# A change to a kernel

A Trainium2 kernel in Tile. Each change is traced through the code before it is run; then its result is given, and at the end why.

## The inputs

From the reference program:

~~~python
kernel_name = 'mk_decoder_postln_d4_seqx_r4_3a42c5'
~~~

The reference program's inputs, by name, type and shape:

~~~text
x: float32 [2, 1024, 256]
ctx_768: float32 [2, 154, 192]
mask_BxS2_bk0: bool [2, 154]
L0_attn_keys: float32 [4, 512, 256]
L0_attn_values: float32 [4, 512, 256]
L0_attn_attn_mask: bool [4, 512]
L0_attn_mu_r: float32 [256]
L0_attn_mu_k: float32 [256]
L0_attn_mu_v: float32 [256]
L0_attn_mu_g: float32 [256]
L0_attn_mu_a: float32 [256]
L0_attn_mu_d: float32 [256]
L0_attn_dA: float32 [256, 64]
L0_attn_dB: float32 [64, 256]
L0_attn_db: float32 [256]
L0_attn_aA: float32 [256, 64]
L0_attn_aB: float32 [64, 256]
L0_attn_ab: float32 [256]
L0_attn_gA: float32 [256, 64]
L0_attn_gB: float32 [64, 256]
L0_attn_rW1: float32 [256, 307]
L0_attn_rb1: float32 [307]
L0_attn_rW2: float32 [307, 256]
L0_attn_rb2: float32 [256]
L0_attn_kW1: float32 [256, 307]
L0_attn_kb1: float32 [307]
L0_attn_kW2: float32 [307, 256]
L0_attn_kb2: float32 [256]
L0_attn_vW1: float32 [256, 307]
L0_attn_vb1: float32 [307]
L0_attn_vW2: float32 [307, 256]
L0_attn_vb2: float32 [256]
L0_attn_oW1: float32 [256, 307]
L0_attn_ob1: float32 [307]
L0_attn_oW2: float32 [307, 256]
L0_attn_ob2: float32 [256]
L0_attn_rem_mult: float32 [256]
L0_attn_iclr_mix: float32 [256]
L0_attn_bonus_mult: float32 [256]
L0_attn_ln_g: float32 [256]
L0_attn_ln_b: float32 [256]
L0_xattn_wq: float32 [256, 256]
L0_xattn_bq: float32 [256]
L0_xattn_wk: float32 [192, 256]
L0_xattn_bk: float32 [256]
L0_xattn_wv: float32 [192, 256]
L0_xattn_bv: float32 [256]
L0_xattn_wo: float32 [256, 256]
L0_xattn_bo: float32 [256]
L0_ffn_rms_weight: float32 [256]
L0_ffn_gate_w: float32 [8, 256]
L0_ffn_w1: float32 [8, 896, 256]
L0_ffn_w2: float32 [8, 256, 896]
L0_ffn_w3: float32 [8, 896, 256]
L1_attn_Wq: float32 [256, 256]
L1_attn_Wkv: float32 [256, 512]
L1_attn_q_g: float32 [16]
L1_attn_q_b: float32 [16]
L1_attn_k_g: float32 [16]
L1_attn_k_b: float32 [16]
L1_attn_Wwin: float32 [256, 32]
L1_attn_bwin: float32 [32]
L1_attn_Wout: float32 [256, 256]
L1_xattn_Wq: float32 [256, 256]
L1_xattn_bq: float32 [256]
L1_xattn_Wk: float32 [192, 256]
L1_xattn_bk: float32 [256]
L1_xattn_Wv: float32 [192, 256]
L1_xattn_bv: float32 [256]
L1_xattn_Wo: float32 [256, 256]
L1_xattn_bo: float32 [256]
L1_ffn_w1: float32 [1024, 256]
L1_ffn_b1: float32 [1024]
L1_ffn_w2: float32 [256, 1024]
L1_ffn_b2: float32 [256]
L2_attn_q_w: float32 [256, 256]
L2_attn_kv_w: float32 [32, 256]
L2_attn_proj_w: float32 [256, 256]
L2_attn_proj_b: float32 [256]
L2_xattn_Wq: float32 [256, 256]
L2_xattn_bq: float32 [256]
L2_xattn_Wk: float32 [192, 256]
L2_xattn_bk: float32 [256]
L2_xattn_Wv: float32 [192, 256]
L2_xattn_bv: float32 [256]
L2_ffn_rW1: float32 [256, 1024]
L2_ffn_rb1: float32 [1024]
L2_ffn_rW2: float32 [1024, 1024]
L2_ffn_rb2: float32 [1024]
L2_ffn_rW3: float32 [1024, 8]
L2_ffn_rb3: float32 [8]
L2_ffn_eW1: float32 [8, 256, 1024]
L2_ffn_eb1: float32 [8, 1024]
L2_ffn_eW2: float32 [8, 1024, 256]
L2_ffn_eb2: float32 [8, 256]
L3_attn_Wq: float32 [256, 256]
L3_attn_Wkv: float32 [128, 256]
L3_attn_Wproj: float32 [256, 256]
L3_xattn_ln_x_g: float32 [192]
L3_xattn_ln_x_b: float32 [192]
L3_xattn_ln_l_g: float32 [256]
L3_xattn_ln_l_b: float32 [256]
L3_xattn_qn_g: float32 [64]
L3_xattn_kn_g: float32 [64]
L3_xattn_Wq: float32 [256, 256]
L3_xattn_Wkv: float32 [512, 192]
L3_xattn_Wlkv: float32 [512, 256]
L3_xattn_Wo: float32 [256, 256]
L3_xattn_bo: float32 [256]
L3_ffn_W1: float32 [1024, 256]
L3_ffn_b1: float32 [1024]
L3_ffn_W2: float32 [256, 1024]
L3_ffn_b2: float32 [256]
~~~

## The kernel

This version passes the check below. Parts that the changes do not touch are left out, as marked.

~~~python
from contextlib import ExitStack
import numpy as np
import concourse.bass as bass
import concourse.tile as tile
from concourse import mybir
from concourse._compat import with_exitstack
F = mybir.dt.float32
BF = mybir.dt.bfloat16
U8 = mybir.dt.uint8
I32 = mybir.dt.int32
AF = mybir.ActivationFunctionType
ALU = mybir.AluOpType
AX = mybir.AxisListType
B, S, D = 2, 1024, 256
T = B * S
NT = T // 128
TPB = S // 128
SK, DC = 154, 192
KH = SK // 2
H, HD = 16, 16
NCH = -(-H * SK // 128)
E0 = 307
NE = 8
# ... lines 24 to 62 left out
def _constants():
    p = np.arange(128)[:, None]
    f = np.arange(128)[None, :]
    one = np.ones((128, 128), bool)
    row = np.arange(NCH)[None, :] * 128 + p
# ... lines 68 to 90 left out
    same = p // 32 == f // 32
# ... lines 92 to 146 left out
class Decoder:
    def __init__(self, ctx, tc, ins, out):
        self.tc, self.nc, self.ins, self.out = tc, tc.nc, ins, out
        nc = tc.nc
        self.per = ctx.enter_context(tc.tile_pool(name="persist", bufs=1))
        self.wp = ctx.enter_context(tc.tile_pool(name="weights", bufs=2))
        self.sp = ctx.enter_context(tc.tile_pool(name="small", bufs=4))
        self.psum_cx = None
        self.psum(4, 2, 2)
        per = self.per
# ... lines 157 to 169 left out
        self.ident = self.k("ident")
        self.ones_row = self.k("ones")[0:1, :]
        self.flip = 0
    def k(self, name):
        w = dict(_CONST)[name]
        return self.cst[:, CST[name]:CST[name] + w]
# ... lines 176 to 178 left out
    def pa(self):
        return self.psa.tile([128, 512], F, name="pa")
    def pt(self):
        return self.pst.tile([128, 512], F, name="pt")
    def po(self):
        return self.pso.tile([128, 512], F, name="po")
    def copy(self, dst, src):
        self.flip ^= 1
        if self.flip:
            self.nc.scalar.copy(dst, src)
        else:
            self.nc.vector.tensor_copy(dst, src)
# ... lines 191 to 194 left out
    def row_pair(self, row, m=128):
        return (self.ones_row[:, :m], row)
    def slot(self):
        return [self.wp.tile([128, SLOT], F, name="w"), 0]
    def load(self, slot, src, p=128):
        K, N = src.shape
        full, rest = divmod(K, p)
        c = full + (1 if rest else 0)
        t, o = slot
        v = t[:, o:o + c * N].rearrange("q (c n) -> q c n", c=c)
        slot[1] = o + c * N
        assert slot[1] <= SLOT
        self.nc.sync.dma_start(v[:p, :full], src[:full * p].rearrange("(c q) n -> q c n", q=p))
        if rest:
            self.nc.sync.dma_start(v[:rest, full], src[full * p:])
# ... lines 210 to 223 left out
    def transpose_pair(self, src):
        ps = self.pt()
        for c in range(2):
            self.nc.tensor.transpose(ps[:, c * 128:(c + 1) * 128], src[:, c * 128:(c + 1) * 128], self.ident)
        return ps[:, 0:256].rearrange("p (c t) -> p c t", c=2)
    def make_xT(self):
        for i in range(NT):
            self.copy(self.xT[:, :, i * 128:(i + 1) * 128], self.transpose_pair(self.x[:, i]))
    def xt(self, c, i):
        return self.xT[:, c, i * 128:(i + 1) * 128]
    def features(self, dst, w, func, bias, src=None, kp=128, n=T, step=512):
        src = self.xT if src is None else src
        for t0 in range(0, n, step):
            t1 = min(n, t0 + step)
            for m in range(2):
                ps = self.pa()
                self.mm(ps[:, :t1 - t0], [(w[:kp, c, m * 128:(m + 1) * 128], src[:kp, c, t0:t1]) for c in range(2)])
                if bias is None:
                    self.copy(dst[:, m, t0:t1], ps[:, :t1 - t0])
# ... lines 243 to 259 left out
    def post_norm(self):
        nc = self.nc
        r = self.sp.tile([128, NT], F, name="rs")
# ... lines 263 to 265 left out
    def load_l0_attn(self):
# ... lines 267 to 272 left out
        for m in "da":
            w[m + "A"] = self.load(s, i[f"L0a_{m}A"])
# ... lines 275 to 283 left out
        return w
    EC = ((0, 128), (128, 128), (256, E0 - 256))
    def hidden(self, h, w1, b1, src, n):
        for m, (o, e) in enumerate(self.EC):
            ps = self.pa()
            self.mm(ps[:e, :n], [(w1[:, c, o:o + e], src[:, c]) for c in range(2)])
            self.nc.scalar.activation(h[:e, m], ps[:e, :n], AF.Gelu, bias=self.col(b1, m, e))
    def l0_attn(self, w, after_loads):
        nc, tc = self.nc, self.tc
        with ExitStack() as cx:
            dram = cx.enter_context(tc.tile_pool(name="l0dram", bufs=1, space=bass.MemoryType.DRAM))
# ... lines 295 to 300 stand in the diff
                pairs = [self.l0_pairs(p, scr, dram, *bh, k, ld) for bh in blocks]
                invert = [self.l0_invert(kept, scr, dram, *bh, ld) for bh in blocks]
                self.weave(inputs[0])
                self.weave(inputs[1], (pairs[0], 1))
                self.weave(inputs[2], (pairs[1], 1), (invert[0], 3))
                self.weave(inputs[3], (pairs[2], 1), (invert[1], 3))
                self.weave(pairs[3], (invert[2], 3), end=False)
            after_loads()
            self.l0_scan(w, scr, cx, k, invert[2:])
    def mixed(self, dst, mu, src):
        for c in range(2):
            self.nc.vector.tensor_scalar(dst[:, c], src[:, c], self.col(mu, c), None, ALU.add)
    def l0_inputs(self, w, p, scr, dram, b, half, kept):
        nc = self.nc
        N, C = 512, self.CK
        t0 = b * S + half * N
        src = self.xT[:, :, t0:t0 + N]
        fx, nv, rk, bt = (kept[n] for n in ("fx", "nv", "rk", "bt"))
        one = lambda n: fx[:, n:n + 1]
        big = lambda name: p.tile([128, 2, N], F, name=name)
        for i in range(t0 // 128, (t0 + N) // 128):
            self.copy(self.xT[:, :, i * 128:(i + 1) * 128], self.transpose_pair(self.x[:, i]))
        def up(i, m):
            h = p.tile([128, 3, N], F, name="h", bufs=2)
            for k, (o, e) in enumerate(self.EC):
                ps = self.pa()
                self.mm(ps[:e], [(w[m + "W1"][:, c, o:o + e], src[:, c]) for c in range(2)])
                nc.scalar.activation(h[:e, k], ps[:e], AF.Gelu, bias=fx[:e, 3 * i + k:3 * i + k + 1])
            return h
        def down(m, h, c):
            ps = self.pa()
            self.mm(ps, [(w[m + "W2"][:e, k, c * 128:(c + 1) * 128], h[:e, k]) for k, (_, e) in enumerate(self.EC)])
            return ps
        h = up(0, "k")
        yield True
        low = p.tile([64, N], F, name="low_a")
        for i, (m, t) in enumerate((("a", low), ("d", kept["low"]))):
            ps = self.pa()
            self.mm(ps[:64], [(w[m + "A"][:, c], src[:, c]) for c in range(2)])
            nc.vector.tensor_scalar(t[:64], ps[:64], fx[:64, 9 + i:10 + i], None, ALU.add)
        yield True
# ... lines 342 to 348 left out
        yield True
        dk = p.tile([128, 4, D], F, name="dk")
        for q in range(2):
            ps = self.pa()
            for a in range(2):
                tt = 2 * q + a
                nc.tensor.matmul(ps[:, a * D:(a + 1) * D], kept["low"][:, tt * 128:(tt + 1) * 128], w["dB"][:65, 0], start=True, stop=True)
# ... lines 356 to 363 left out
        for tt in range(4):
            for c in range(2):
                o = tt * 16 + c * 8
                nc.tensor.matmul(ps[:, o:o + 8], sq[:, c, tt * 128:(tt + 1) * 128], self.k("hmask"), start=True, stop=True)
# ... lines 368 to 371 left out
        yield True
        h = up(1, "v")
        yield True
        pt = self.pt()
        for tt in range(4):
            nc.tensor.transpose(pt[:16, tt * 128:(tt + 1) * 128], rn[:, tt * 16:(tt + 1) * 16], self.ident)
        rT = p.tile([16, N], F, name="rT")
        nc.scalar.copy(rT, pt[:16])
# ... lines 380 to 383 left out
        yield True
        for c in range(2):
            ps = self.pa()
            self.mm(ps, [(kept["spread"][:, c * 128:(c + 1) * 128], rT)])
# ... lines 388 to 390 left out
        for c in range(2):
            sums = []
            for kind in ("own", "ahead"):
                ps = self.pa()
                for tt in range(4):
                    nc.tensor.matmul(ps[:, tt * 128:(tt + 1) * 128], dk[:, tt, c * 128:(c + 1) * 128], kept[kind], start=True, stop=True)
                sums.append(ps)
# ... lines 398 to 402 left out
        yield True
        h = up(2, "r")
        yield True
# ... lines 406 to 409 left out
        chunked = lambda a: a.rearrange("p c (n t) -> p c n t", t=C)
        nc.vector.tensor_tensor(bt, ik, prev, ALU.mult)
        for c in range(2):
            nc.vector.tensor_tensor(nv[:, c, :, 0], chunked(kn)[:, c], chunked(inv)[:, c], ALU.mult)
            nc.vector.tensor_tensor(nv[:, c, :, 1], chunked(v)[:, c], chunked(inv)[:, c], ALU.mult)
            nc.scalar.activation(iclr[:, c], iclr[:, c], AF.Identity, bias=one(14 + c), scale=self.col("L0_attn_iclr_mix", c))
            nc.vector.tensor_tensor(rk[:, c, :, 1], chunked(iclr)[:, c], chunked(k)[:, c], ALU.mult)
        yield True
        rr, bon = big("sq"), big("kn")
        for c in range(2):
            nc.vector.tensor_tensor(chunked(rr)[:, c], chunked(r)[:, c], rk[:, c, :, 1], ALU.mult)
        for c in range(2):
            ps = self.pa()
# ... lines 423 to 435 stand in the diff
        nc = self.nc
        st = p.tile([128, B, 6], F, name="yst", bufs=1)
        mv = p.tile([128, B, 2], F, name="ymv", bufs=1)
        rs = p.tile([128, B], F, name="yrs", bufs=1)
        for b in range(B):
            nc.vector.bn_stats(st[:, b], y[:, b])
            nc.vector.bn_aggr(mv[:, b], st[:, b])
        self.rstd(rs, mv[:, :, 1], self.eps6)
        for b in range(B):
            nc.vector.tensor_scalar(y[:, b], y[:, b], mv[:, b, 0:1], rs[:, b:b + 1], ALU.subtract, ALU.mult)
        yield True
        z = p.tile([128, 2, B, 128], F, name="zo", bufs=1)
        pz = self.pt()
        for c in range(2):
            for b in range(B):
                o = (c * B + b) * 128
                nc.tensor.transpose(pz[:, o:o + 128], y[:, b, c * 128:(c + 1) * 128], self.ident)
# ... lines 453 to 455 left out
        yield True
# ... lines 457 to 461 left out
        yield True
# ... lines 463 to 468 left out
        yield True
        h = p.tile([128, 3, 256], F, name="ho", bufs=1)
        self.hidden(h, w["oW1"], "L0_attn_ob1", z, 256)
        yield True
        for b in range(B):
            ps = self.pa()
            self.mm(ps[:, :D], [(h[:e, k, b * 128:(b + 1) * 128], w["oW2"][:e, k]) for k, (_, e) in enumerate(self.EC)]
                    + [self.row_pair(w["ob2"])])
            self.residual(b * TPB + s, ps[:, :D])
# ... lines 478 to 491 left out
    def masked_heads(self, dst, src, n):
        sh = [128, 8, n]
        self.nc.gpsimd.tensor_tensor(dst, src.unsqueeze(1).to_broadcast(sh),
                                     self.k("hmask").unsqueeze(2).to_broadcast(sh), ALU.mult)
    def xattn(self, w, after_loads, layer, clip):
# ... lines 497 to 499 left out
        with ExitStack() as cx:
            dram = cx.enter_context(tc.tile_pool(name="xadram", bufs=1, space=bass.MemoryType.DRAM))
            p1 = cx.enter_context(tc.tile_pool(name="xa1", bufs=1))
            p = cx.enter_context(tc.tile_pool(name="xa", bufs=2))
            kx, vb = self.xattn_keys(w, layer, p1, p, dram)
# ... lines 505 to 511 left out
            for i in range(NT):
                b = i // TPB
                e = p.tile([128, H, SK], F, name="e")
                mx = p.tile([128, H], F, name="mx")
                for c in range(2):
                    for h0, n in ((0, 3), (3, 3), (6, 2)):
# ... lines 518 to 520 left out
                        g = slice(c * 8 + h0, c * 8 + h0 + n)
                        sub = nc.vector
                        if clip is not None:
                            nc.vector.tensor_scalar(e[:, g], s3, clip, -clip, ALU.min, ALU.max)
                            s3, sub = e[:, g], nc.gpsimd
                        nc.vector.tensor_reduce(mx[:, g], s3, AX.X, ALU.max)
                        sub.tensor_tensor(e[:, g], s3, mx[:, g].unsqueeze(2).to_broadcast([128, n, SK]), ALU.subtract)
                    g = slice(c * 8, c * 8 + 8)
                    nc.scalar.activation(e[:, g], e[:, g], AF.Exp, scale=0.25)
                eT = p.tile([128, NCH, 128], F, name="eT")
                flat = e.rearrange("p h k -> p (h k)")
                for k0 in range(0, NCH, 4):
                    ps = self.pt()
                    for k in range(k0, k0 + 4):
                        r = chunks[k][2]
                        nc.tensor.transpose(ps[:r, (k - k0) * 128:(k - k0 + 1) * 128], flat[:, k * 128:k * 128 + r], self.ident)
# ... lines 537 to 542 left out
                for k, (h0, n, r) in enumerate(chunks):
                    if k == 0:
                        dst, src = av[:, :H * 17], vz[:, b].rearrange("p h d -> p (h d)")
                    else:
                        dst, src = av[:, h0 * 17:(h0 + n) * 17], vb[:r, b, k, 0:n].rearrange("p a d -> p (a d)")
                    nc.tensor.matmul(dst, eT[:r, k], src, start=(k == 0), stop=(k == NCH - 1))
                self.attend_out(p, i, av, w["o"], w["bo"])
    def normalise(self, p, av, heads=H, hd=HD):
# ... lines 551 to 558 left out
    def attend_out(self, p, i, av, wo, bo, heads=H, hd=HD):
# ... lines 560 to 604 left out
    IF = 896
# ... lines 606 to 608 left out
    def l0_ffn(self, w, after_loads):
        nc, tc = self.nc, self.tc
        NB, NC = self.NB, self.IF // 128
        with ExitStack() as cx:
            dram = cx.enter_context(tc.tile_pool(name="f0dram", bufs=1, space=bass.MemoryType.DRAM))
# ... lines 614 to 634 left out
            with tc.tile_pool(name="f0b", bufs=1) as pb:
# ... lines 636 to 645 left out
            at = lambda a, j: bass.IndirectOffsetOnAxis(ap=idx[:, a, j:j + 1], axis=0)
            with tc.tile_pool(name="f0w", bufs=4) as pw:
# ... lines 648 to 654 left out
                def turn(j):
                    xgT = p.tile([128, 2, 128], F, name="xgT")
                    ps = self.transpose_pair(ready[j][1])
                    for c in range(2):
                        nc.vector.tensor_scalar(xgT[:, c], ps[:, c], self.col("L0_ffn_rms_weight", c), None, ALU.mult)
                    ready[j] += (xgT,)
                def up(j):
                    wt, _, xgT = ready[j]
                    half = self.IF * 2
# ... lines 664 to 705 left out
    def l1_attn(self, w, after_loads):
        nc, tc = self.nc, self.tc
        after_loads()
        W = 17
        PADS = S + W - 1
        G = 4
        with ExitStack() as cx:
            dram = cx.enter_context(tc.tile_pool(name="w1dram", bufs=1, space=bass.MemoryType.DRAM))
# ... lines 714 to 718 left out
            with tc.tile_pool(name="w1z", bufs=1) as p:
# ... lines 720 to 727 left out
            with tc.tile_pool(name="w1b", bufs=2) as p, tc.tile_pool(name="w1c", bufs=1) as pb:
# ... lines 729 to 731 left out
                for g in range(NT // G):
                    for i in range(g * G, g * G + G):
                        self.copy(self.xT[:, :, i * 128:(i + 1) * 128], self.transpose_pair(self.x[:, i]))
                    for i in range(g * G, g * G + G):
# ... lines 736 to 740 left out
                        flat = qk[:, i].rearrange("p a d -> p (a d)")
# ... lines 742 to 746 left out
                        heads = flat.rearrange("p (a d h) -> p a d h", a=2, h=H)
# ... lines 748 to 757 left out
                    for i in range(g * G, g * G + G):
                        b, r = divmod(i, TPB)
                        heads = qk[:, i].rearrange("p a (d h) -> p a d h", h=H)
                        nc.vector.tensor_tensor(heads, heads, var[:, i].unsqueeze(2).to_broadcast([128, 2, HD, H]), ALU.mult)
                        for a in range(2):
                            s3 = qk[:, i, a].rearrange("p (d h) -> p d h", h=H)
                            row = lambda t: w[t][:, a * HD:(a + 1) * HD].unsqueeze(2).to_broadcast([128, HD, H])
# ... lines 765 to 776 left out
            with tc.tile_pool(name="w1d", bufs=2) as p:
                wins = {}
                def window(i, n, t):
                    b, r = divmod(i, TPB)
                    win = p.tile([128, W, D], F, name="win_" + n)
                    src = bass.AP(tensor=t[b].tensor, offset=t[b].offset + r * 128 * D, ap=[[D, 128], [1, W * D]])
# ... lines 783 to 840 left out
        nc.vector.tensor_reduce(r, w, AX.X, ALU.add, apply_absolute_value=True)
# ... lines 842 to 868 left out
    def l1_ffn(self, w, after_loads):
# ... lines 870 to 872 left out
        with ExitStack() as cx:
# ... lines 874 to 885 left out
            for g in range(4):
# ... lines 887 to 908 left out
                for k in range(4):
# ... lines 910 to 914 left out
                    for m in range(2):
                        pt = self.pt()
# ... lines 917 to 930 left out
    def l2_attn(self, w, after_loads):
# ... lines 932 to 934 left out
        W = 64
        with ExitStack() as cx:
# ... lines 937 to 956 left out
            for i in range(NT):
# ... lines 958 to 960 left out
                for c in range(2):
# ... lines 962 to 971 left out
                    pt = self.pt()
# ... lines 973 to 986 left out
    def l2_xattn(self, w, after_loads):
# ... lines 988 to 990 left out
        with ExitStack() as cx:
# ... lines 992 to 1005 left out
            for i in range(NT):
# ... lines 1007 to 1016 left out
                pt = self.pt()
# ... lines 1018 to 1042 left out
    def l2_ffn(self, w, after_loads):
# ... lines 1044 to 1047 left out
        with ExitStack() as cx:
            dram = cx.enter_context(tc.tile_pool(name="m0", bufs=1, space=bass.MemoryType.DRAM))
# ... lines 1050 to 1059 left out
            with tc.tile_pool(name="m2", bufs=1) as p:
# ... lines 1061 to 1080 left out
            with tc.tile_pool(name="m3", bufs=1) as p:
# ... lines 1082 to 1086 left out
            at = lambda a, j, n: bass.IndirectOffsetOnAxis(ap=idx[:n, a, j:j + 1], axis=0)
            def fetch(e):
                got = []
# ... lines 1090 to 1094 left out
            got = fetch(0)
            for e in range(NE):
# ... lines 1097 to 1102 left out
                for k, (o, n) in enumerate(parts):
                    pt = self.pt()
# ... lines 1105 to 1107 left out
                if e + 1 < NE:
                    got = fetch(e + 1)
# ... lines 1110 to 1125 left out
    def l3_attn(self, w, after_loads):
# ... lines 1127 to 1129 left out
        NH = 20
        with ExitStack() as cx:
# ... lines 1132 to 1138 left out
            for i in range(NT):
# ... lines 1140 to 1155 left out
                half = [128, NH, 8]
# ... lines 1157 to 1166 left out
            for i in range(NT):
# ... lines 1168 to 1172 left out
                src = [(kx, i, "own")] + ([(old, i - 1, "prev")] if r else [])
# ... lines 1174 to 1205 left out
    def l3_xattn(self, w, after_loads):
# ... lines 1207 to 1209 left out
        NH, HW = 4, 64
        NK = SK + S
        with ExitStack() as cx:
# ... lines 1213 to 1228 left out
            for n in range(4):
                nc.vector.tensor_scalar(ctx[:, n], ctx[:, n], mv[:, n, 0:1], rs[:, n:n + 1], ALU.subtract, ALU.mult)
                pt = self.pt()
# ... lines 1232 to 1257 left out
            for b in range(B):
# ... lines 1259 to 1262 left out
                for n in range(10):
                    if n < 2:
                        rows, k0 = KH, n * KH
                        o = b * SK + k0
                        pairs = [(cT[:, c, o:o + KH], w["Wkv"][:96, c]) for c in range(2)]
                    else:
                        rows, k0 = 128, SK + (n - 2) * 128
                        pairs = [(self.xt(c, b * TPB + n - 2), w["Wlkv"][:, c]) for c in range(2)]
# ... lines 1271 to 1274 left out
                    pt = self.pt()
# ... lines 1276 to 1294 left out
    def l3_ffn(self, w, after_loads):
# ... lines 1296 to 1298 left out
        with tc.tile_pool(name="t1", bufs=2) as p:
# ... lines 1300 to 1311 left out
    NB = 2 * NT + NE - 1
# ... lines 1313 to 1317 left out
    def running_count(self, p, cnt, groups):
        nc = self.nc
        flat = lambda a: a.rearrange("p n e -> p (n e)")
        sh = [128, NT, NE]
        tot, place, before = p.tile(sh, F, name="tot"), p.tile(sh, F, name="place"), p.tile(sh, F, name="before")
# ... lines 1323 to 1335 left out
    def l0_blocks(self, p, h1, h2):
# ... lines 1337 to 1340 left out
        place, before, tot = self.running_count(p, cnt, 1)
        n, nb, end = (p.tile([128, NE], F, name=a) for a in ("n", "nb", "end"))
# ... lines 1343 to 1368 left out
    def pair_rows(self, p, pb, pr, NB):
# ... lines 1370 to 1377 left out
        two = lambda a: a.rearrange("p c n -> p (c n)").unsqueeze(2)
# ... lines 1379 to 1382 left out
        G = 8
# ... lines 1384 to 1391 left out
        row, t = p.tile([128, NB], F, name="row"), p.tile([128, NB], F, name="rowt")
# ... lines 1393 to 1402 left out
    def add_pairs(self, yd, m1, m2):
        nc = self.nc
        with self.tc.tile_pool(name="pairs", bufs=2) as py:
# ... lines 1406 to 1418 left out
    def psum(self, a, t, o):
        self.psum_close()
        cx = self.psum_cx = ExitStack()
        PS = bass.MemoryType.PSUM
        self.psa, self.pst, self.pso = [cx.enter_context(self.tc.tile_pool(name=n, bufs=b, space=PS))
                                        for n, b in (("psa", a), ("pst", t), ("pso", o))]
# ... lines 1425 to 1428 left out
    def l3_xattn_tile(self, p, i, b, qT, kT, kc, v, mrow, w):
        nc = self.nc
        HW, NK = 64, SK + S
        tok = slice(i * 128, (i + 1) * 128)
        half = [slice(0, HW), slice(HW, 128)]
        oT = p.tile([128, 2, 128], F, name="oT")
        for c in range(2):
            wide = {}
# ... lines 1437 to 1465 left out
            at = {}
            jobs = [(n, a) for n in range(2) for a in range(2)] + [(n, a) for a in range(2) for n in range(2, 10)]
            for g in range(5):
                pt = self.pt()
# ... lines 1470 to 1496 left out
    def xattn_keys(self, w, layer, p1, p, dram):
# ... lines 1498 to 1503 left out
        for b in range(B):
            vd = dram.tile([NCH * 128, HD], F, name=f"vd{b}")
            rows = vd[0:H * SK].rearrange("(h k) d -> k h d", h=H)
            for c in range(2):
# ... lines 1508 to 1512 left out
                self.copy(v, ps[:KH, :D])
# ... lines 1514 to 1522 left out
            for a in range(2):
                m = vmask[:, :, a].unsqueeze(2)
# ... lines 1525 to 1527 left out
    CK = 32
    def weave(self, main, *sides, end=True):
        for _ in main:
            for g, n in sides:
                for _ in range(n):
                    next(g, None)
        for g, _ in sides if end else ():
            for _ in g:
                pass
    def l0_fixed(self, w, kept, p):
# ... lines 1538 to 1540 left out
        fx = kept.tile([128, 18], F, name="fx")
        ps = self.pa()
        jobs = [(m + "W1", m, o, e, 3 * i + k, f"L0_attn_{m}b1", k)
                for i, m in enumerate("kvr") for k, (o, e) in enumerate(self.EC)]
        jobs += [(m + "A", m, 0, 64, 9 + i, None, 0) for i, m in enumerate("adg")]
        for n, m, o, e, at, b1, k in jobs:
            for c in range(2):
                nc.tensor.matmul(ps[:e, at:at + 1], w[n][:, c, o:o + e], self.col("L0_attn_mu_" + m, c), start=(c == 0), stop=(c == 1))
            if b1:
                nc.vector.tensor_tensor(fx[:e, at:at + 1], ps[:e, at:at + 1], self.col(b1, k, e), ALU.add)
            else:
                nc.vector.tensor_copy(fx[:e, at:at + 1], ps[:e, at:at + 1])
# ... lines 1553 to 1556 left out
        NCK = 512 // self.CK
        k = {"fx": fx, "own": c0[:, 0:128], "ahead": c0[:, 128:256], "spread": c0[0:16, 256:512]}
        k["nv"] = p.tile([128, 2, NCK, 2, self.CK], F, name="nv")
        k["rk"] = p.tile([128, 2, NCK, 2, self.CK], F, name="rk")
        k["bt"] = p.tile([128, 2, 512], F, name="bt")
        k["low"] = p.tile([65, 512], F, name="low_d")
        nc.gpsimd.memset(k["rk"], 0.0)
        nc.gpsimd.memset(k["low"][64:65], 1.0)
        return k
    def l0_pairs(self, p, scr, dram, b, half, kept, lds):
        nc = self.nc
        C = self.CK
        nv, rk, bt = (kept[n] for n in ("nv", "rk", "bt"))
        ld = lds[b, half] = dram.tile([2, 4, 2, 2, C, 256], F, name=f"ld{b}{half}")
        for c in range(2):
            for tt in range(4):
                tok = slice(tt * 128, (tt + 1) * 128)
                bx = p.tile([128, 8, 128], F, name="bx", bufs=2)
                nc.vector.tensor_tensor(bx, bt[:, c, tok].unsqueeze(1).to_broadcast([128, 8, 128]),
                                        self.k("hmask").unsqueeze(2).to_broadcast([128, 8, 128]), ALU.mult)
                lg = self.pa()
                for u in range(2):
                    for a in range(2):
                        n = 4 * tt + 2 * u + a
                        j = 2 * u + a
                        nc.tensor.matmul(lg[64 * a:64 * a + 64, u * 256:(u + 1) * 256],
                                         nv[:, c, n].rearrange("p a t -> p (a t)"), bx[:, :, j * C:(j + 1) * C],
                                         start=True, stop=True)
                pt = self.pt()
                for i, src in enumerate((nv, rk)):
                    for u in range(2):
                        n = 4 * tt + 2 * u
                        o = i * 256 + u * 128
                        nc.tensor.transpose(pt[:, o:o + 128], src[:, c, n:n + 2].rearrange("p n a t -> p (n a t)"), self.ident)
                lgs = p.tile([128, 2, 8, C], F, name="lgs", bufs=2)
                nc.vector.tensor_tensor(lgs.rearrange("p u h t -> p (u h) t"), lg.rearrange("p (n t) -> p n t", t=C),
                                        self.k("later").unsqueeze(1).to_broadcast([128, 16, C]), ALU.mult)
                for a in range(2):
                    nc.sync.dma_start(ld[c, tt, :, a].rearrange("u s x -> s u x"),
                                      lgs[64 * a:64 * a + C].rearrange("p u h t -> p u (h t)"))
                pk = p.tile([128, 512], F, name="pk", bufs=2)
                nc.scalar.copy(pk, pt)
# ... lines 1599 to 1614 stand in the diff
        flat = lds[b, half].rearrange("c t u a s x -> (c t u a) s x")
        li = p.tile([128, C, 2, C], F, name="li")
        mi = p.tile([128, C, 2, C], F, name="mi")
        for q in range(4):
            nc.sync.dma_start(li[32 * q:32 * q + 32].rearrange("p s h t -> p s (h t)"), flat[:, :, q * 64:(q + 1) * 64])
        nc.gpsimd.memset(mi, 0.0)
        mf = mi.rearrange("p s h t -> p (s h t)")
        for h in range(2):
            nc.gpsimd.memset(mf[:, h * C:h * C + (C - 1) * 65 + 1:65], 1.0)
        yield True
        for s in range(C - 1):
            n = C - 1 - s
            sh = [128, s + 1, 2, n]
            pr = p.tile([128, 512], F, name="pr")
            prod = pr[:, 0:(s + 1) * 2 * n].rearrange("p (c h t) -> p c h t", c=s + 1, h=2)
            nc.vector.tensor_tensor(prod, li[:, s, :, s + 1:].unsqueeze(1).to_broadcast(sh),
                                    mi[:, 0:s + 1, :, s].unsqueeze(3).to_broadcast(sh), ALU.mult)
# ... lines 1632 to 1641 stand in the diff
        for a, b in zip(pe, pe[1:]):
            self.tc.add_manual_dep(b, a.name, how, reason="order of the program")
    def l0_steps(self, w, scr, cx, kept, late):
        nc, tc = self.nc, self.tc
        since = len(nc.cur_bb.bb.instructions)
        p = cx.enter_context(tc.tile_pool(name="l0s", bufs=2))
        state = lambda: p.tile([128, 4, 128], F, name="S4", bufs=6)
        X = state()
        nc.gpsimd.memset(X, 0.0)
        late = (x for g in late for x in g)
        step = lambda g, n=1: [next(g, None) for _ in range(n)]
        fm, groups, y = {}, {}, {}
# ... lines 1654 to 1677 stand in the diff
                    if k % 2:
                        step(output)
                    step(late, 1 if k else 0)
            else:
                step(reading, 4)
                step(output, 2)
        step(reading, 9)
        step(output, 9)
        for g in (self.l0_output(w, p, y[TPB - 1], TPB - 1, kept["fx"]),):
            step(g, 9)
        self.in_order(since)
# ... lines 1689 to 1825 stand in the diff
        nc.vector.tensor_tensor(cnt, h1, h2, ALU.add)
        place, _, _ = self.running_count(p, cnt, B)
        rank, ex, pb, pr = (p.tile([128, 2, NT], F, name=a) for a in ("rank", "ex", "pb", "pr"))
        desc = self.k("desc").unsqueeze(1).to_broadcast([128, NT, NE])
        for c, (h, m) in enumerate(((h1, m1), (h2, m2))):
            nc.vector.tensor_tensor(cnt, h, place, ALU.mult)
            nc.vector.tensor_reduce(rank[:, c], cnt, AX.X, ALU.add)
            nc.vector.tensor_tensor(cnt, h, desc, ALU.mult)
            nc.vector.tensor_reduce(ex[:, c], cnt, AX.X, ALU.add)
        drop = p.tile([128, 2, NT], F, name="drop")
        nc.vector.tensor_scalar(drop, rank, float(CAP), None, ALU.is_ge)
        for c, m in enumerate((m1, m2)):
            nc.vector.tensor_tensor(pr[:, c], m, drop[:, c], ALU.mult)
            nc.vector.tensor_tensor(m, m, pr[:, c], ALU.subtract)
        nc.vector.tensor_scalar(rank[:, :, TPB:], rank[:, :, TPB:], float(CAP), None, ALU.add)
# ... lines 1841 to 1848 left out
    def run(self):
        loads = [getattr(self, "load_" + n) for n in self.LAYERS]
        w = loads[0]()
        for i, name in enumerate(self.LAYERS):
            nxt = []
            def after_loads(i=i, nxt=nxt):
                if i + 1 < len(loads):
                    nxt.append(loads[i + 1]())
# ... lines 1857 to 1863 left out
def tile_decoder(ctx: ExitStack, tc: tile.TileContext, ins: dict, out: bass.AP):
    ctx.enter_context(tc.nc.allow_non_contiguous_dma(reason="strided feature-major scratch"))
    Decoder(ctx, tc, ins, out).run()
def kernel(**inputs):
# ... lines 1868 to 1878 left out
    return r.results[0]["out_0_dram"].reshape(B, S, D)
~~~

## The check

Each version is built for the chip and then run in the instruction-level simulator with its race detector on. The run must end, and the outputs must be finite and agree with the reference within bounds. A version can fail by a data race, a semaphore race, a deadlock, NaN or inf, wrong values, a read of memory that it has not written, or a refusal by the build. The simulator fills memory that was never written with NaN and refuses most reads of bytes that still belong to an earlier tile. Tile gives a tile its slot at its first write; tiles of one tag take their slots in the order in which the code first writes them, while other ready work may be reordered; a deadlock over slots is found when the kernel is built. The race detector takes semaphore waits and drains, with what follows from them, as order. Queue order serves between TensorE's matmuls and transposes, except in the row-tile case below; on another engine it does not order a compute instruction's write after an earlier compute instruction's read, whatever the distance. It also counts as data races, when nothing orders them, two engines on one PSUM bank and 32-partition quadrant, reads included; two matmuls from different row tiles of one tiling mode into one bank and quadrant; and two Pool instructions in which different Q7 cores both read or both write the same 16 partitions, the cores being counted from each operand's start partition. A wait on an engine's compute instruction covers its earlier compute instructions. Most reads of SBUF or PSUM bytes last written under another tensor's name are refused, padding included.

## Change 1, to the kernel above

~~~diff
--- before.py
+++ after.py
@@ -295,6 +295,11 @@
             kept = cx.enter_context(tc.tile_pool(name="l0i", bufs=1))
             scr, ld = {}, {}
             blocks = [(b, half) for half in range(2) for b in range(B)]
+            for half in range(2):
+                for n in ("b", "d", "r", "bonus"):
+                    scr[n, half] = dram.tile([B, D, 512], F, name=f"s_{n}{half}")
+                scr["pk", half] = dram.tile([4, 2, B, 128, 2, 2, 128], F, name=f"pk{half}")
+                scr["md", half] = dram.tile([16, B, self.CK, 2, 256], F, name=f"md{half}")
             with tc.tile_pool(name="l0a", bufs=1) as p:
                 k = self.l0_fixed(w, kept, p)
                 inputs = [self.l0_inputs(w, p, scr, dram, *bh, k) for bh in blocks]
@@ -423,13 +428,12 @@
             self.mm(ps, [(self.k("heads"), rr[:, c])])
             nc.vector.scalar_tensor_tensor(bon[:, c], ps, one(16 + c), v[:, c], ALU.mult, ALU.mult)
         for n, a in (("b", bt), ("d", dec), ("r", r), ("bonus", bon)):
-            t = scr[n, b, half] = dram.tile([D, N], F, name=f"s_{n}{b}{half}")
-            nc.sync.dma_start(t.rearrange("(c q) t -> q c t", q=128), a)
+            nc.sync.dma_start(scr[n, half][b].rearrange("(c q) t -> q c t", q=128), a)
         yield True
     def l0_scan(self, w, scr, cx, kept, late):
         nc, tc = self.nc, self.tc
-        self.psum(2, 2, 2)
-        with tc.tile_pool(name="l0y", bufs=2, space=bass.MemoryType.PSUM) as self.psx:
+        self.psum(2, 2, 1)
+        with tc.tile_pool(name="l0y", bufs=1, space=bass.MemoryType.PSUM) as self.psx:
             self.l0_steps(w, scr, cx, kept, late)
         self.psum(4, 2, 2)
     def l0_output(self, w, p, y, s, fx):
@@ -1599,16 +1603,16 @@
                 yield True
                 gp = self.po()
                 for u in range(2):
-                    for a in range(2):
-                        A, Br = slice(64 * a, 64 * a + C), slice(64 * a + C, 64 * a + 64)
-                        for h in range(8):
+                    for h in range(8):
+                        for a in range(2):
+                            A, Br = slice(64 * a, 64 * a + C), slice(64 * a + C, 64 * a + 64)
                             o = u * 128 + h * HD
                             nc.tensor.matmul(gp[A, o:o + HD], lgs[Br, u, h], pk[Br, 256 + o:256 + o + HD], start=True, stop=True)
                 for a in range(2):
                     A = slice(64 * a, 64 * a + C)
                     nc.scalar.copy(pk[A, 256:512], gp[A, 0:256])
-                t = scr["pk", b, half * 4 + tt, c] = dram.tile([128, 512], F, name=f"pk{b}{half}{tt}{c}")
-                nc.sync.dma_start(t, pk)
+                for u in range(2):
+                    nc.sync.dma_start(scr["pk", half][tt, u, b, :, :, c], pk.rearrange("p (x u n) -> p u x n", x=2, u=2)[:, u])
     def l0_invert(self, p, scr, dram, b, half, lds):
         nc = self.nc
         C = self.CK
@@ -1632,10 +1636,10 @@
             dst = mi[:, 0:s + 1, :, s + 1:]
             nc.vector.tensor_tensor(dst, dst, prod, ALU.subtract)
             yield True
-        md = scr["md", b, half] = dram.tile([2, 4, 2, 2, C, 256], F, name=f"md{b}{half}")
-        flat = md.rearrange("c t u a s x -> (c t u a) s x")
         for q in range(4):
-            nc.sync.dma_start(flat[:, :, q * 64:(q + 1) * 64], mi[32 * q:32 * q + 32].rearrange("p s h t -> p s (h t)"))
+            for c in range(2):
+                at = 32 * q + 16 * c
+                nc.sync.dma_start(scr["md", half][:, b, :, c, q * 64:(q + 1) * 64], mi[at:at + 16].rearrange("p s h t -> p s (h t)"))
     def in_order(self, since):
         how = mybir.DependencyInfo(mybir.DependencyClass.NoSync, mybir.DependencyReason.DATA)
         pe = [i for i in self.nc.cur_bb.bb.instructions[since:] if i.engine == mybir.EngineType.PE]
@@ -1654,24 +1658,26 @@
         reading = output = iter(())
         for n in range(4 * TPB + 2):
             s, j = divmod(n, 4)
-            if n % 2 == 0:
-                q = n // 2
-                if n % 4 == 0 and s < TPB:
+            if n < 4 * TPB:
+                if j == 0:
                     fm[s] = self.l0_fetch(p, scr, s)
                     y[s] = p.tile([128, B, D], F, name="yo")
-                if q < 2 * TPB:
-                    groups[q] = self.l0_group(p, scr, q), []
-                if q:
-                    o = q - 1
+                rows = self.l0_rows(p, scr, n)
+                if j == 0:
+                    fm[s] |= self.l0_fetch(p, scr, s, "r", "bonus")
+            if n % 2 == 0:
+                if n < 4 * TPB:
+                    groups[n // 2] = self.l0_group(p, scr, n // 2), []
+                if n:
+                    o = n // 2 - 1
                     reading = self.l0_read(p, o, fm[o // 2], *groups[o], y[o // 2])
                     step(reading)
-            if n == 4 * s + 2 and s:
+            if j == 2 and s:
                 step(output, 9)
                 output = self.l0_output(w, p, y[s - 1], s - 1, kept["fx"])
             if n < 4 * TPB:
-                (pk, mt), states = groups[n // 2]
-                states.append(X)
-                for k, X in enumerate(self.l0_chain(p, fm[s], pk, mt, X, j, state if n + 1 < 4 * TPB else None)):
+                groups[n // 2][1].append((X, rows[0]))
+                for k, X in enumerate(self.l0_chain(p, fm[s], *rows, X, j, state if n + 1 < 4 * TPB else None)):
                     if n < 2:
                         self.keep_busy()
                     step(reading)
@@ -1689,137 +1695,155 @@
     def keep_busy(self):
         ps = self.pa()
         self.nc.tensor.matmul(ps, self.ident, self.xT[:, 0, 0:512], start=True, stop=True)
-    def l0_fetch(self, p, scr, s):
+    def l0_fetch(self, p, scr, s, *names):
         half, tt = divmod(s, 4)
         fm = {}
-        for n, bufs in (("b", 2), ("d", 3), ("r", 3), ("bonus", 3)):
-            t = fm[n] = p.tile([128, B, 2, 128], F, name="f_" + n, bufs=bufs)
-            for b in range(B):
-                self.nc.sync.dma_start(t[:, b], scr[n, b, half].rearrange("(c q) t -> q c t", q=128)[:, :, tt * 128:(tt + 1) * 128])
+        for n in names or ("b", "d"):
+            t = fm[n] = p.tile([128, 4, 160 if n == "b" else 128], F, name="f_" + n, bufs=2 if n == "b" else 3)
+            self.nc.sync.dma_start(t[:, :, 0:128], scr[n, half][:, :, tt * 128:(tt + 1) * 128].rearrange("b (c q) t -> q (b c) t", q=128))
+            if n == "b":
+                self.nc.gpsimd.memset(t[:, :, 128:160], 0.0)
         return fm
+    def l0_rows(self, p, scr, n):
+        half, i = divmod(n, 16)
+        tt, u, a = i // 4, i // 2 % 2, i % 2
+        rw = p.tile([128, 2, 256], F, name="rw", bufs=6)
+        mt = p.tile([128, 2, 256], F, name="mt", bufs=3)
+        for b in range(B):
+            self.nc.sync.dma_start(mt[64 * b:64 * b + self.CK], scr["md", half][i, b])
+            self.nc.sync.dma_start(rw[64 * b:64 * b + 64], scr["pk", half][tt, u, b, 64 * a:64 * a + 64].rearrange("p x c n -> p x (c n)"))
+        return rw, mt
     def l0_group(self, p, scr, q):
-        C = self.CK
-        s, u = divmod(q, 2)
-        half, tt = divmod(s, 4)
-        pk = p.tile([128, 2, 4, 128], F, name="pk4", bufs=4)
-        mt = p.tile([128, 4, 256], F, name="mt4", bufs=3)
+        half, i = divmod(q, 8)
+        tt, u = divmod(i, 2)
+        pk = p.tile([128, 4, 128], F, name="pk4", bufs=3)
         for b in range(B):
-            for c in range(2):
-                g = 2 * b + c
-                self.nc.sync.dma_start(pk[:, :, g], scr["pk", b, s, c].rearrange("p (x u n) -> p x u n", x=2, u=2)[:, :, u])
-                for a in range(2):
-                    self.nc.sync.dma_start(mt[64 * a:64 * a + C, g], scr["md", b, half][c, tt, u, a])
-        return pk, mt
-    def l0_chain(self, p, fm, pk, mt, X, j, state):
+            self.nc.sync.dma_start(pk[:, 2 * b:2 * b + 2], scr["pk", half][tt, u, b, :, 0])
+        return pk
+    def l0_chain(self, p, fm, rw, mt, X, j, state):
         nc = self.nc
         C = self.CK
         wide = [128, 4, 128]
         flat = lambda t: t.rearrange("p g n -> p (g n)")
-        a = j % 2
-        A, AB = slice(64 * a, 64 * a + C), slice(64 * a, 64 * a + 64)
-        row = pk[:, 1]
-        dc = fm["d"][:, :, :, j * C + C - 1].rearrange("p b c -> p (b c)")
-        bs = self.po()
-        for g in range(4):
-            b, c = divmod(g, 2)
-            nc.tensor.matmul(bs[A, g * 128:(g + 1) * 128], fm["b"][:, b, c, j * C:(j + 1) * C], X[:, g], start=True, stop=True)
-        rhs = p.tile(wide, F, name="rhs4", bufs=1)
-        nc.vector.tensor_tensor(flat(rhs)[A], bs[A], flat(row)[A], ALU.add)
+        halves = lambda t: t.rearrange("p (b n) -> p b n", b=B)
+        A = [slice(64 * b, 64 * b + C) for b in range(B)]
+        AB = [slice(64 * b, 64 * b + 64) for b in range(B)]
+        each = [(b, c) for c in range(2) for b in range(B)]
+        po = self.po()
+        for b, c in each:
+            g = 2 * b + c
+            nc.tensor.matmul(po[AB[b], c * 128:(c + 1) * 128], fm["b"][:, g, j * C:j * C + 64], X[:, g], start=True, stop=True)
+        rhs = p.tile([128, 256], F, name="rhs4")
+        nc.vector.tensor_tensor(rhs, po[:, 0:256], rw[:, 1], ALU.add)
         if state:
             md, Xd = p.tile(wide, F, name="md4", bufs=1), p.tile(wide, F, name="Xd4")
             for g in range(4):
-                nc.scalar.mul(md[:, g], self.k("heads"), dc[:, g:g + 1])
-                nc.scalar.mul(Xd[:, g], X[:, g], dc[:, g:g + 1])
+                dc = fm["d"][:, g, j * C + C - 1:j * C + C]
+                nc.scalar.mul(md[:, g], self.k("heads"), dc)
+                nc.scalar.mul(Xd[:, g], X[:, g], dc)
         yield X
-        tp = self.po()
-        for g in range(4):
-            for h in range(8):
-                o = h * HD
-                nc.tensor.matmul(tp[A, g * 128 + o:g * 128 + o + HD], mt[A, g, h * C:(h + 1) * C], rhs[A, g, o:o + HD], start=True, stop=True)
-            if g == 1:
+        for h in range(8):
+            for b, c in each:
+                o = c * 128 + h * HD
+                nc.tensor.matmul(po[A[b], 256 + o:256 + o + HD], mt[A[b], c, h * C:(h + 1) * C], rhs[A[b], o:o + HD], start=True, stop=True)
+            if h == 3:
                 yield X
-        nc.scalar.mul(flat(row)[A], tp[A], -1.0)
+        nc.scalar.mul(rw[A[0], 1], po[A[0], 256:512], -1.0)
+        nc.vector.tensor_scalar(rw[A[1], 1], po[A[1], 256:512], -1.0, None, ALU.mult)
         yield X
         if state:
-            sp = self.po()
-            for g in range(4):
-                nc.tensor.matmul(sp[:, g * 128:(g + 1) * 128], pk[AB, 0, g], row[AB, g], start=True, stop=True)
-            nc.vector.tensor_tensor(flat(md), sp, flat(md), ALU.mult)
+            sp = self.psx.tile([128, 1024], F, name="sp")
+            for b, c in each:
+                o = c * 128
+                nc.tensor.matmul(sp[:, 512 * b + o:512 * b + o + 128], rw[AB[b], 0, o:o + 128], rw[AB[b], 1, o:o + 128], start=True, stop=True)
+            nc.vector.tensor_tensor(halves(flat(md)), halves(sp)[:, :, 0:256], halves(flat(md)), ALU.mult)
             X = state()
             nc.vector.tensor_tensor(flat(X), flat(md), flat(Xd), ALU.add)
         yield X
-    def l0_read(self, p, q, fm, packed, S, y):
+    def l0_read(self, p, q, fm, pk, kept, y):
         nc = self.nc
         C = self.CK
         u = q % 2
-        pk = packed[0]
-        def turn(g):
-            b, c = divmod(g, 2)
-            rx = p.tile([128, 8, 64], F, name="rx")
-            nc.vector.tensor_tensor(rx, fm["r"][:, b, c, 64 * u:64 * u + 64].unsqueeze(1).to_broadcast([128, 8, 64]),
+        def spread(g):
+            rx[g] = p.tile([128, 8, 64], F, name="rx")
+            nc.vector.tensor_tensor(rx[g], fm["r"][:, g, 64 * u:64 * u + 64].unsqueeze(1).to_broadcast([128, 8, 64]),
                                     self.k("hmask").unsqueeze(2).to_broadcast([128, 8, 64]), ALU.mult)
+        def state(a):
             pt = self.pt()
-            for i, src in enumerate((pk[:, 1, g], S[0][:, g], S[1][:, g])):
-                nc.tensor.transpose(pt[:, i * 128:(i + 1) * 128], src, self.ident)
-            tk = p.tile([128, 3, 128], F, name="tk", bufs=3)
-            nc.scalar.copy(tk.rearrange("p i n -> p (i n)"), pt[:, 0:384])
-            return rx, tk
-        def pairs(g, k):
-            rx, tk = got[g]
-            if k != 1:
-                qy[g] = self.pa()
-            for a in range(2) if k is None else (k,):
-                nc.tensor.matmul(qy[g][64 * a:64 * a + 64, 0:256], tk[:, 0, a * 64:(a + 1) * 64], rx[:, :, a * C:(a + 1) * C], start=True, stop=True)
-            if k != 0:
-                qs[g] = p.tile([128, 8, C], F, name="qs")
-                nc.vector.tensor_tensor(qs[g], qy[g][:, 0:256].rearrange("p (h t) -> p h t", t=C),
-                                        self.k("upto").unsqueeze(1).to_broadcast([128, 8, C]), ALU.mult)
+            for g in range(4):
+                nc.tensor.transpose(pt[:, g * 128:(g + 1) * 128], kept[a][0][:, g], self.ident)
+            sT[a] = p.tile([128, 4, 128], F, name="sT", bufs=3)
+            nc.scalar.copy(sT[a].rearrange("p g n -> p (g n)"), pt)
+        def pairs(g):
+            qy = self.pa()
+            for a in range(2):
+                nc.tensor.matmul(qy[64 * a:64 * a + 64, 0:256], tk[:, a, g % 2, 64 * (g // 2):64 * (g // 2) + 64], rx[g][:, :, a * C:(a + 1) * C], start=True, stop=True)
+            qs[g] = p.tile([128, 8, C], F, name="qs")
+            nc.vector.tensor_tensor(qs[g], qy[:, 0:256].rearrange("p (h t) -> p h t", t=C),
+                                    self.k("upto").unsqueeze(1).to_broadcast([128, 8, C]), ALU.mult)
         def from_state(g):
-            b, c = divmod(g, 2)
             for a in range(2):
                 j = 2 * u + a
-                o = b * 256 + c * 128
-                nc.tensor.matmul(fm["out"][j * C:(j + 1) * C, o:o + 128], fm["r"][:, b, c, j * C:(j + 1) * C], got[g][1][:, 1 + a], start=True, stop=False)
+                nc.tensor.matmul(fm["out"][j * C:(j + 1) * C, g * 128:(g + 1) * 128], fm["r"][:, g, j * C:(j + 1) * C], sT[a][:, g], start=True, stop=False)
         def from_pairs(g):
-            b, c = divmod(g, 2)
             for h in range(8):
                 for a in range(2):
                     j = 2 * u + a
-                    R, AB = slice(j * C, (j + 1) * C), slice(64 * a, 64 * a + 64)
+                    AB = slice(64 * a, 64 * a + 64)
                     o = h * HD
-                    at = b * 256 + c * 128 + o
-                    nc.tensor.matmul(fm["out"][R, at:at + HD], qs[g][AB, h], pk[AB, 0, g, o:o + HD], start=False, stop=(h == 7))
-        got, qy, qs = {}, {}, {}
+                    at = g * 128 + o
+                    nc.tensor.matmul(fm["out"][j * C:(j + 1) * C, at:at + HD], qs[g][AB, h], pk[AB, g, o:o + HD], start=False, stop=(h == 7))
+        def end(b):
+            pd = self.pt()
+            for i, n in enumerate(("d", "bonus")):
+                for k in range(2):
+                    o = i * 256 + k * 128
+                    nc.tensor.transpose(pd[:, o:o + 128], fm[n][:, 2 * b + k], self.ident)
+            db = p.tile([128, 512], F, name="db")
+            nc.scalar.copy(db, pd)
+            nc.vector.tensor_tensor(y[:, b], fm["out"][:, b * 256:(b + 1) * 256], db[:, 0:256], ALU.mult)
+            nc.vector.tensor_tensor(y[:, b], y[:, b], db[:, 256:512], ALU.add)
+        rx, qs, sT = {}, {}, {}
         if u == 0:
             fm["out"] = self.psx.tile([128, 512], F, name="y_ps")
-        got[0] = turn(0)
-        yield True
-        for g in (0, 2):
-            pairs(g, None)
-            got[g + 1] = turn(g + 1)
-            yield True
-            pairs(g + 1, 0)
-            yield True
-            pairs(g + 1, 1)
-            from_state(g)
-            yield True
-            from_pairs(g)
-            from_state(g + 1)
-            if g == 0:
-                got[2] = turn(2)
-            from_pairs(g + 1)
-            if u:
-                b = g // 2
-                pd = self.pt()
-                for i, n in enumerate(("d", "bonus")):
-                    for k in range(2):
-                        o = i * 256 + k * 128
-                        nc.tensor.transpose(pd[:, o:o + 128], fm[n][:, b, k], self.ident)
-                db = p.tile([128, 512], F, name="db")
-                nc.scalar.copy(db, pd)
-                nc.vector.tensor_tensor(y[:, b], fm["out"][:, b * 256:(b + 1) * 256], db[:, 0:256], ALU.mult)
-                nc.vector.tensor_tensor(y[:, b], y[:, b], db[:, 256:512], ALU.add)
-            yield True
+        pt = self.pt()
+        for a in range(2):
+            for c in range(2):
+                o = a * 256 + c * 128
+                nc.tensor.transpose(pt[:, o:o + 128], kept[a][1][:, 1, c * 128:(c + 1) * 128], self.ident)
+        tk = p.tile([128, 2, 2, 128], F, name="tk")
+        nc.scalar.copy(tk.rearrange("p a c n -> p (a c n)"), pt)
+        spread(0)
+        yield True
+        state(0)
+        pairs(0)
+        spread(1)
+        yield True
+        pairs(1)
+        spread(2)
+        yield True
+        state(1)
+        yield True
+        from_state(0)
+        from_pairs(0)
+        pairs(2)
+        spread(3)
+        yield True
+        from_state(1)
+        from_pairs(1)
+        yield True
+        pairs(3)
+        yield True
+        from_state(2)
+        from_pairs(2)
+        yield True
+        if u:
+            end(0)
+        from_state(3)
+        from_pairs(3)
+        if u:
+            end(1)
+        yield True
     def l2_places(self, p, m1, m2, h1, h2):
         nc = self.nc
         cnt = p.tile([128, NT, NE], F, name="cnt")
~~~

### Trace

1. Diff by hunk.
 - `l0_attn`: DRAM tiles per half, `s_*` [B,D,512], `pk` [4,2,B,128,2,2,128], `md` [16,B,32,2,256], replace tiles per block.
 - `l0_inputs`: writes `scr[n, half][b]`.
 - `l0_scan`: PSUM pools become 2, 2, 1 and a one-buffer `l0y`.
 - `l0_pairs`: `h` moves outside `a`; two stores per `pk`.
 - `l0_invert`: eight stores of 16 partitions.
 - `l0_steps`: rows loaded per chunk; `kept` holds (X, rw).
 - `l0_fetch`, `l0_rows`, `l0_group`: tags f_b (160 wide, padded), rw 6, mt 3, pk4 3.
 - `l0_chain`: batch on partition halves; one `po` bank, two-bank `sp`.
 - `l0_read`: nine stages, tags rx, qs, sT, tk.

2. PSUM space. `psum(2, 2, 1)` takes 5 banks. `l0y` holds `sp` [128,1024] fp32 = 4 KiB = 2 banks, and `y_ps` = 1 bank. The total is 8, exactly the 8 banks.

3. Does the packed scratch keep its index? `pk.rearrange("p (x u n) -> p u x n")[:, u]` is [128,2,128]; the target `[tt, u, b, :, :, c]` is p, x, n. For n=0: half 0, tt=0, u=0, a=0, rows 0:64. For n=13: tt=3, u=0, a=1, rows 64:128. For n=31: half 1, i=15, tt=3, u=1, a=1. The transposes lay rows out as (chunk of pair, nv/rk slot, t), so 64a selects the chunk. `rw` becomes [64b+row, x, c*128+n].

4. Inverse matrices. Partitions in `li` are 32q + (c t u a), with c worth 16. `at = 32q + 16c` therefore leaves t*4+2u+a = i, the first index of `md`. Source [16,32,64] matches target [16,32,64]. All q, c, b are stored, so `md[i, b]` is complete.

5. Is the half-1 `md` written in program order before n=16 reads it? `l0_invert` has 1+31 yields. `weave(pairs[3], (invert[2], 3))` gives 24 steps with the eight printed yields of pairs, leaving 8 yields, and invert[3] has 32. The end is reached at call 41. The chain yields four times, three of which step `late`: 48 calls by n=15. Half 0 is a separate tensor, so its reads do not meet these stores.

6. First fetch. `b (c q) t -> q (b c) t`: stride of b is 256*512, of c is 128*512, so (b c) merges. The tile slice [128,4,128] agrees. The pad 128:160 is memset by Pool, from partition 0. At j=3 the stationary slice is 96:160, all written; at j=0 it is 0:64, where the upper 32 columns belong to the next chunk and are finite.

7. Chain, first matmuls: K=128, output partitions 64b:64b+64, columns 0:256 of `po`. Both b and c fill all 128 rows, so `po[:, 0:256]` is wholly written when Vector reads it, and `rw[:, 1]` is wholly loaded. The extra rhs rows 32:64 and 96:128 are never read, since the next matmuls take `rhs[A[b], ...]`.

8. Row tiles in `po`. The triangular matmuls have K=32 at rows 64b and output at 64b: b=0 quadrant 0, b=1 quadrant 2. No quadrant gets two row tiles. They need `rhs`, which follows Vector's read of the same bank. Scalar reads quadrant 0 and Vector quadrant 2 afterwards; the Trainium skill's PSUM page states that different quadrants of one bank may be accessed together. The next chunk's `po` waits for both readers through the single slot.

9. State product. K=64 row tiles at 0 and 64 both write all 128 partitions, which would collide in one bank. Columns are `512 * b + o`: b=0 goes to bank 0 of `sp`, b=1 to bank 1. `halves(sp)[:, :, 0:256]` reads columns 0:256 and 512:768, each written by c=0,1. In `md4`, g*128 = b*256+c*128, so the halves correspond. Each matmul output is 128 columns and stays in one bank. Vector has one PSUM and one SBUF input.

10. Are `rw` halves correct for that product? Rows A receive minus the triangular result, by Scalar for b=0 and by Vector for b=1 (start partition 64, 32 partitions). Rows 32:64 and 96:128 keep the loaded second-slot rows. That is what the old `row[AB, g]` held.

11. Reading schedule. A reading is made at n=2(o+1), stepped once, then 4 times in each of two chunks: 9. The new generator has 9 yields. For o=15, n=32 gives 1+4 and n=33 gives 4. `end(1)` precedes the ninth yield, so `y[s-1]` is complete before `l0_output` is made at n=4s+2, and the final one after `step(reading, 9)`.

12. `tk`: transposing `rw[:, 1, c]` gives columns 64b+row; the read uses c = `g % 2`, b = `g // 2`. It starts at n=2o+2, after both chains have updated `rw`. `pk4[:, 2b:2b+2]` takes x=0, matching the nv rows used by `from_pairs`.

13. Accumulation in `y_ps`. `from_state(g)` has start=True and clears bits for its bank and quadrant, as the Trainium skill's PSUM page describes. Order is state(0), pairs(0), state(1), pairs(1), and so on, so each clear meets only closed groups. Row tile a writes only quadrant 2u+a, hence one K=64 row tile per quadrant. `end(0)` reads while `from_state(3)` would write the same bank; it is one tile, so the accesses are serialised by bank. The next `y_ps` is first written in the following reading's `from_state(0)`, after `end(1)`.

14. Could TensorE order from `in_order` lock against slots? qs has 2: qs[2] comes after `from_pairs(0)`, qs[3] after `from_pairs(1)`. rx has 2: `spread(2)` follows `pairs(0)`, `spread(3)` follows `pairs(2)`. sT has 3 with two live per reading, both released by `from_state(3)`. tk ends at `pairs(3)`. rw needs about three of 6; pk4 two of 3. f_d and f_r for s end at n=4s+5, before the third successor at 4s+12. S4: X is last read by `state(1)` in n=2o+2, far inside 6. Every release is emitted before the write that needs it.

15. `l0_pairs` reorder: lgs rows 64a+32 to output 64a; each quadrant still has one row tile, and each product has disjoint columns.

16. SBUF: pk4+mt4+rhs4+tk were 16+12+2+4.5 = 34.5 KiB; rw, pk4, mt, rhs4, tk, sT are 12+6+6+2+4+6 = 36, plus 1 for f_b. Growth is about 2.5 KiB per partition. The full total is in omitted lines.

17. Weighing. The riskiest access is the two-row-tile write to `sp`, closed by `512 * b + o`; next is the half-1 `md` read, closed by 48 against 41. Remaining doubt is the unseen SBUF total and the omitted output lines. No printed line leads to a fault, so a pass is expected.

Verdict before the run: it passes the check (chance of passing: 83 in 100).

### Result

The version passed the check. It also gave the right result on a Trainium2 chip.

## Why change 1 passed

A near version failed with a data race:

~~~text
PsumBankConflict: PSUM bank conflict (core 0): PE WRITE(po_3184) and the earlier PE WRITE(po_3184) both use PSUM bank 6, partitions 0-31, and nothing orders them: the earlier instruction is PE instruction #1653 and engine PE is only synchronized with PE instructions through #1648. PSUM collision: two Tensor Engine matmuls from different row tiles (stationary operands at SBUF partitions 0 and 32, tiling mode 32x128) write the same PSUM bank quadrant (partitions 0-127 and 0-127) without ordering. The PE array runs different row tiles of one tiling mode concurrently; on trn2 this is NRT error 1004 (PSUM_COLLISION) at 4 or more fp32 columns per matmul and silently wrong sums at 1-2 columns.
[cut]
~~~

From that version to this one (the hunks that bear on the fault; 11 others are left out):

~~~diff
--- before.py
+++ after.py
@@ -1746,31 +1742,27 @@
                 nc.scalar.mul(md[:, g], self.k("heads"), dc)
                 nc.scalar.mul(Xd[:, g], X[:, g], dc)
-            sp = self.po()
-            for g in range(4):
-                nc.tensor.matmul(sp[:, G[g]], rw[R[g], 1], rw[R[g], 3], start=True, stop=False)
         yield X
-        tp = self.po()
         for h in range(8):
-            for g in range(4):
-                o = h * HD
-                nc.tensor.matmul(tp[R[g], o:o + HD], mt[R[g], h * C:(h + 1) * C], rhs[R[g], o:o + HD], start=True, stop=True)
+            for b, c in each:
+                o = c * 128 + h * HD
+                nc.tensor.matmul(po[A[b], 256 + o:256 + o + HD], mt[A[b], c, h * C:(h + 1) * C], rhs[A[b], o:o + HD], start=True, stop=True)
             if h == 3:
                 yield X
-        tau = p.tile([128, 128], F, name="tau", bufs=6)
-        nc.scalar.mul(tau, tp[:, 0:128], -1.0)
-        taus.append(tau)
+        nc.scalar.mul(rw[A[0], 1], po[A[0], 256:512], -1.0)
+        nc.vector.tensor_scalar(rw[A[1], 1], po[A[1], 256:512], -1.0, None, ALU.mult)
         yield X
         if state:
-            for g in range(4):
-                nc.tensor.matmul(sp[:, G[g]], rw[R[g], 0], tau[R[g]], start=False, stop=True)
-            nc.vector.tensor_tensor(flat(md), sp, flat(md), ALU.mult)
+            sp = self.psx.tile([128, 1024], F, name="sp")
+            for b, c in each:
+                o = c * 128
+                nc.tensor.matmul(sp[:, 512 * b + o:512 * b + o + 128], rw[AB[b], 0, o:o + 128], rw[AB[b], 1, o:o + 128], start=True, stop=True)
+            nc.vector.tensor_tensor(halves(flat(md)), halves(sp)[:, :, 0:256], halves(flat(md)), ALU.mult)
             X = state()
             nc.vector.tensor_tensor(flat(X), flat(md), flat(Xd), ALU.add)
         yield X
-    def l0_read(self, p, q, fm, packed, S, taus, y):
+    def l0_read(self, p, q, fm, pk, kept, y):
         nc = self.nc
         C = self.CK
         u = q % 2
-        pk, tk = packed
         def spread(g):
             rx[g] = p.tile([128, 8, 64], F, name="rx")
~~~

The likeliest break was the state product. Its stationary operands `rw[AB[b], 0, o:o + 128]` start at partition 0 for b=0 and at 64 for b=1. Both row tiles write all 128 partitions. Columns `512 * b + o` put row tile 0 in the first bank of the [128, 1024] fp32 tile `sp` and row tile 64 in the second. The two products inside one bank share a row tile, so queue order serves.

The near version issued `nc.tensor.matmul(sp[:, G[g]], rw[R[g], 1], rw[R[g], 3], ...)` for four g. The definitions of `R` and `G` are not printed. The message's partitions 0 and 32 and tiling 32x128 imply that `R[g]` is 32 rows from 32g, so K is 32, and the four `G[g]` all lie in the 512 columns of one `self.po()` bank. The message names `po_3184`, stationary partitions 0 and 32, tiling 32x128, and writes to partitions 0-127. That fits the g=0 and g=1 matmuls; the later `tau` products had the same shape.

The rule is in the message and in the Trainium skill's PSUM page: different row tiles of one tiling mode may not write one bank and quadrant unordered, and PE queue order does not help. Among the K=32 matmuls in `po` and the K=64 matmuls in `y_ps` each row tile keeps its own output quadrants: `A[b]`, and chunk `j` of parity `a`.

The trace in hindsight. Step 9 decided it: it takes the two K=64 row tiles over 128 partitions and separates them by `512 * b + o`. Steps 8, 13 and 15 close the other row-tile places.

Recounted: 8 banks; 41 calls needed against 48 made; 9 yields against 9 steps; 34.5 KiB against 36 plus 1.

Step 16 rested on left-out lines for the SBUF total, and step 17 kept the output lines as a doubt. The pass settles that the space suffices and that the schedule builds. The chip's right result supports the row-tile separation there.

To carry over. When matmuls are batched by moving operands to different partition offsets with K below 128, list each one's stationary start partition, output quadrants and bank. Different row tiles of one tiling mode that reach the same quadrants need different PSUM banks, or a wait or an explicit drain between them, because PE queue order does not separate them.
